# A change to a kernel

A Trainium2 kernel in raw Bass. Each change is traced through the code before it is run; then its result is given, and at the end why.

## The inputs

The reference program's inputs, by name, type and shape:

~~~text
x: float32 [4, 256, 256]
ctx_2048: float32 [4, 256, 256]
mask_BxSxS2_ff0: float32 [4, 256, 256]
L0_attn_Wqkv: float32 [256, 2560]
L0_attn_Wo: float32 [2048, 256]
L0_xattn_wq: float32 [256, 256]
L0_xattn_bq: float32 [256]
L0_xattn_wk: float32 [256, 256]
L0_xattn_bk: float32 [256]
L0_xattn_wv: float32 [256, 256]
L0_xattn_bv: float32 [256]
L0_xattn_wo: float32 [256, 256]
L0_xattn_bo: float32 [256]
L0_ffn_Wr: float32 [16, 256]
L0_ffn_br: float32 [16]
L0_ffn_W1: float32 [1024, 256]
L0_ffn_W2: float32 [256, 1024]
~~~

## The kernel

This version passes the check below. Parts that the changes do not touch are left out, as marked.

~~~python
from contextlib import ExitStack
import numpy as np
import concourse.bass as bass
from concourse import mybir
F32 = mybir.dt.float32
F32R = mybir.dt.float32r
BF16 = mybir.dt.bfloat16
ACT = mybir.ActivationFunctionType
ALU = mybir.AluOpType
AX_X = mybir.AxisListType.X
P = 128
B, T, C = 4, 256, 256
TT = T // P
CK = C // P
NH, NKV, HD = 16, 2, 128
PAIRS = NH // 2
QUADS = NH // 4
SCALE = 0.08838834764831845
SOFTCAP = 30.0
XH, XD = 16, C // 16
XPAIRS = XH // 2
XW = 2 * XD
NBLK, BLK, TOPK = 16, 64, 4
HID = NBLK * BLK
HT = HID // P
EPS_LN, EPS_Q, QMAX = 1e-5, 1e-8, 127.0
ROUND = 12582912.0
NBANK = 7
NEAR = 3
CONSTS = 12
PIECES = 5
PW = (NH + 2 * NKV) * HD // PIECES
def attention_ops(b):
    ops = [("split_x", b, 0), ("rot", b, 0), ("val", b, 0)]
    for s in range(PAIRS + 6):
        if s < PAIRS:
            ops.append(("rot", b, s + 1))
        j = s - 2
        if 0 <= j < PAIRS:
            ops.append(("near", b, j))
            if j % 2:
                ops.append(("far", b, j // 2))
        j = s - 4
        if 0 <= j < PAIRS:
            ops += [("mix", b, 2 * j), ("mix", b, 2 * j + 1)]
        if 0 <= j - 1 < PAIRS:
            ops.append(("turn", b, j - 1))
        if 0 <= j - 2 < PAIRS:
            ops.append(("proj", b, j - 2))
    ops.append(("norm1", b, 0))
    return ops
def rest_ops(b):
    ops = [("ctx", b, 0), ("ctx", b, 1), ("quant_x", b, 0), *(("turn_k", b, i) for i in range(QUADS)),
           ("turn_x", b, 0), ("query", b, 0), ("turn_q", b, 0)]
    for hp in range(XPAIRS + 1):
        if hp < XPAIRS:
            ops.append(("xscore", b, hp))
        if hp % 2 == 0 and hp + 2 < XPAIRS:
            ops.append(("turn_q", b, hp // 2 + 1))
        if hp >= 1:
            ops += [("turn_p", b, 2 * hp - 2), ("turn_p", b, 2 * hp - 1)]
            if hp % 2 == 0:
                ops.append(("xmix", b, hp // 2 - 1))
    ops += [("turn_o", b, 0), ("turn_o", b, 1), ("quant_o", b, 0), ("turn_ox", b, 0), ("outproj", b, 0),
            ("turn_z", b, 0), ("route", b, 0), ("turn_r", b, 0), ("turn_m", b, 0),
            ("hidden", b, 0), ("ffn", b, 0)]
    return ops
def merge(first, second):
    out, j = [], 0
    for i, op in enumerate(first):
        out.append(op)
        until = (i + 1) * len(second) // len(first)
        out += second[j:until]
        j = until
    return out
def make_plan():
    plan = []
    for op in attention_ops(0):
        kind, _, i = op
        if kind == "rot" and i == 0:
            plan += [("piece", 0, 0), ("piece", 0, 1)]
        if kind == "rot" and i % 2 and i < PAIRS - 1:
            plan.append(("piece", 0, (i + 3) // 2))
        if kind == "proj" and i == 0:
            plan += [("prep", 0, 0), ("prep", 0, 1)]
        plan.append(op)
    for b in range(B - 1):
        plan += merge(attention_ops(b + 1), rest_ops(b))
    return plan + rest_ops(B - 1)
BANKS = {"rot": 1, "val": 1, "near": 1, "far": 1, "mix": 1, "turn": 1, "ctx": 1, "turn_x": 1, "query": 1,
         "turn_k": 1, "turn_q": 1, "xscore": 2, "turn_p": 1, "xmix": 1, "turn_o": 1, "turn_ox": 1,
         "outproj": 1, "turn_z": 1, "route": 1, "turn_r": 1, "turn_m": 1, "hidden": HT, "ffn": 1,
         "prep": 2}
PER = {"x_hi": 1, "x_lo": 1, "roped": 3 * (PAIRS + 1), "rotated": PAIRS + 1, "values": 1,
       "capped": PAIRS + QUADS, "expd": PAIRS + QUADS, "causal": PAIRS + QUADS, "attn_rec": NH,
       "attn": NH, "attn_T": PAIRS, "projected": PAIRS,
       "ln1": 8, "ln2": 11, "ln3": 8, "rstd1": 1, "rstd2": 1, "rstd3": 1,
       "kv": 8, "quant_y": 7, "quant_o": 7, "y_T": 1, "query": 5, "k_T": QUADS, "q_T": QUADS,
       "xmasked": 5 * XPAIRS, "xexp": 4 * XPAIRS, "probs_T_even": XPAIRS, "probs_T_odd": XPAIRS,
       "xout": QUADS, "xattn": 2 * TT, "o_T": 1, "z_T": 1, "logits": 1, "route": 11, "route_exp": 1,
       "mask_T": 1, "gelu": HT // 2, "masked": HT // 2, "stored": 16}
def build_decoder(nc, x, xT, ctxT, mask, wqkv, wo, wkvT, xwq, xwo, xbias, wrT, br, w1T, w2T,
                  cos, sin, ident, out):
    plan = make_plan()
    where = {}
    n_uses = 0
    for kind, b, i in plan:
        for k in range(BANKS.get(kind, 0)):
            where[kind, b, i, k] = n_uses
            n_uses += 1
    used = sorted(where, key=where.get)
    with ExitStack() as ctx:
        def sb(name, shape, dt=F32, parts=P):
            return ctx.enter_context(nc.sbuf_tensor(name, [parts, *shape], dt))
        def sem(name):
            return ctx.enter_context(nc.semaphore(name))
        banks = [ctx.enter_context(nc.psum_tensor(f"bank{i}", [P, 512], F32)) for i in range(NBANK)]
        acc = ctx.enter_context(nc.psum_tensor("acc", [P, TT, C], F32))
        stage = sb("stage", [3, CK, PW])
# ... lines 120 to 137 left out
        xT_s, x_s = sb("xT_s", [CK, T]), sb("x_s", [TT, C])
        x_hi, x_lo = sb("x_hi", [CK, T], F32R), sb("x_lo", [CK, T], F32R)
# ... lines 140 to 160 left out
        q_tmp = sb("q_tmp", [TT, C])
# ... lines 162 to 171 left out
        rank = sb("rank", [TT, NBLK])
# ... lines 173 to 183 left out
        filled = sem("filled")
        x_in, xtok_in, ctx_in, mask_in = sem("x_in"), sem("xtok_in"), sem("ctx_in"), sem("mask_in")
        piece_in = [sem(f"piece_in{i}") for i in range(PIECES)]
        tables_in, wkv_in, xw_in, xbias_in = sem("tables_in"), sem("wkv_in"), sem("xw_in"), sem("xbias_in")
# ... lines 188 to 192 left out
        def count(name, b, i=0):
            return b * PER[name] + i + 1
        def wait_for(eng, name, b, i=0):
            if b >= 0:
                eng.wait_ge(sig[name], count(name, b, i))
        def bank(kind, b, i=0, k=0):
            return banks[where[kind, b, i, k] % NBANK]
        def wait_filled(eng, kind, b, i=0, k=0):
            if b >= 0:
                eng.wait_ge(filled, where[kind, b, i, k] + 1)
        tiles = [(k, i) for k, b_, i in attention_ops(0) if k in ("near", "far")]
        tile_at = {t: n for n, t in enumerate(tiles)}
        def released(key):
            kind, b, i, k = key
            table = {
                "rot": ("roped", 3 * i + 2), "val": ("values", 0),
                "near": ("capped", tile_at.get(("near", i))), "far": ("capped", tile_at.get(("far", i))),
                "mix": ("attn", i), "turn": ("attn_T", i), "ctx": ("kv", 4 * i + 1), "turn_x": ("y_T", 0),
                "query": ("query", 1), "turn_k": ("k_T", i), "turn_q": ("q_T", i),
                "xscore": ("xmasked", 5 * i + 2 * k + 1),
                "turn_p": ("probs_T_odd" if i % 2 else "probs_T_even", i // 2), "xmix": ("xout", i),
                "turn_o": ("xattn", 2 * i + 1), "turn_ox": ("o_T", 0), "outproj": ("ln2", 1),
                "turn_z": ("z_T", 0), "route": ("logits", 0), "turn_r": ("route", 1), "turn_m": ("mask_T", 0),
                "hidden": ("gelu" if k % 2 == 0 else "masked", k // 2), "ffn": ("ln3", 0),
            }
            if kind == "prep":
                return (xw_T_done if k == 0 else xw_scale_done), i + 1
            name, n = table[kind]
            return sig[name], count(name, b, n)
        block = ctx.enter_context(nc.Block())
        @block.sync
        def _(sp):
            rows = lambda a: a.rearrange("(k p) n -> p k n", p=P)
            order = [PIECES - 1, *range(PIECES - 1)]
            def load_x(b):
                if b >= 1:
                    wait_for(sp, "x_lo", b - 1)
                sp.dma_start(xT_s[:], rows(xT[b])).then_inc(x_in, 16)
            def load_tokens(b):
                wait_for(sp, "ln1", b - 1, 7)
                sp.dma_start(x_s[:], rows(x[b])).then_inc(xtok_in, 16)
            def load_context(b):
                wait_filled(sp, "ctx", b - 1, 1)
                sp.dma_start(ctx_s[:], rows(ctxT[b])).then_inc(ctx_in, 16)
            def load_mask(b):
                wait_for(sp, "xmasked", b - 1, 5 * XPAIRS - 2)
                sp.dma_start(mask_s[:], rows(mask[b])).then_inc(mask_in, 16)
            load_x(0)
            sp.dma_start(stage[:, 0], rows(wqkv[:, order[0] * PW:(order[0] + 1) * PW])).then_inc(piece_in[0], 16)
            sp.dma_start(cos_s[:], cos).then_inc(tables_in, 16)
            sp.dma_start(sin_s[:], sin).then_inc(tables_in, 16)
            sp.dma_start(ident_s[:], ident).then_inc(tables_in, 16)
            for n, c in enumerate(order[1:], start=1):
                if n >= 3:
                    sp.wait_ge(piece_lo, n - 2)
                sp.dma_start(stage[:, n % 3], rows(wqkv[:, c * PW:(c + 1) * PW])).then_inc(piece_in[n], 16)
            sp.dma_start(wo_s[:], rows(wo)).then_inc(wo_in, 16)
            load_tokens(0)
            for w, a in enumerate((xwq, xwo)):
                sp.dma_start((z, y1)[w][:], rows(a)).then_inc(xw_in, 16)
            sp.dma_start(bias_s[:].rearrange("p a c -> p (a c)"), xbias.partition_broadcast(P)).then_inc(xbias_in, 16)
            sp.dma_start(wkv_s[:], rows(wkvT)).then_inc(wkv_in, 16)
            load_context(0)
            load_mask(0)
            load_x(1)
            sp.dma_start(w1_s[:], rows(w1T)).then_inc(ffn_in, 16)
            sp.dma_start(w2_s[:], rows(w2T)).then_inc(ffn_in, 16)
            sp.dma_start(wr_s[:], rows(wrT)).then_inc(route_in, 16)
            sp.dma_start(br_s[:], br).then_inc(route_in, 16)
            for b in range(B):
                if b + 1 < B:
                    load_tokens(b + 1)
                    load_context(b + 1)
                    if b + 2 < B:
                        load_x(b + 2)
                    load_mask(b + 1)
                wait_for(sp, "ln3", b, 7)
                sp.dma_start(rows(out[b]), y3).then_inc(sig["stored"], 16)
            sp.wait_ge(sig["stored"], 16 * B)
        @block.tensor
        def _(pe):
            mm, transpose = nc.tensor.matmul, nc.tensor.transpose
            def claim(kind, b, i=0, k=0):
                n = where[kind, b, i, k]
                if n >= NBANK:
                    pe.wait_ge(*released(used[n - NBANK]))
                return banks[n % NBANK]
            def three_pass(ps, lhs, rhs, k, last):
                for n, (i, j) in enumerate(((0, 0), (0, 1), (1, 0))):
                    ins = mm(ps, lhs[i], rhs[j], start=(k == 0 and n == 0), stop=(last and n == 2))
                return ins
            def rot(b, i):
                ps = claim("rot", b, i)
                wait_for(pe, "x_lo", b)
                pe.wait_ge(piece_lo, 1 if i == 0 else 2 + (i - 1) // 2)
                for m in range(2):
                    c0 = (NH + m if i == 0 else 2 * i - 2 + m) * HD
                    for k in range(CK):
                        w = [a[:, k, c0:c0 + HD] for a in (wq_hi, wq_lo)]
                        ins = three_pass(ps[:, m * T:(m + 1) * T], w, [x_hi[:, k, :], x_lo[:, k, :]], k, k == CK - 1)
                ins.then_inc(filled, 1)
            def val(b):
                ps = claim("val", b)
                wait_for(pe, "x_lo", b)
                c0 = (NH + NKV) * HD
                for t in range(TT):
                    for k in range(CK):
                        xk = [a[:, k, t * P:(t + 1) * P] for a in (x_hi, x_lo)]
                        w = [a[:, k, c0:c0 + NKV * HD] for a in (wq_hi, wq_lo)]
                        ins = three_pass(ps[:, t * C:(t + 1) * C], xk, w, k, k == CK - 1)
                ins.then_inc(filled, 1)
            def near(b, j):
                ps = claim("near", b, j)
                wait_for(pe, "rotated", b, j + 1)
                mm(ps[:, :], k_T[:, j // 4, 0:P], q_T[:, j % 4].rearrange("p h q -> p (h q)"),
                   start=True, stop=True).then_inc(filled, 1)
            def far(b, i):
                ps = claim("far", b, i)
                wait_for(pe, "rotated", b, 2 * i + 2)
                s = (2 * i) % 4
                mm(ps[:].rearrange("p (h q) -> p h q", h=4), k_T[:, i // 2, P:T],
                   q_T[:, s:s + 2, :, P:T].rearrange("p a h q -> p (a h) q"),
                   start=True, stop=True).then_inc(filled, 1)
            def mix(b, i):
                j, t = divmod(i, 2)
                ps = claim("mix", b, i)
                wait_for(pe, "values", b)
                wait_for(pe, "causal", b, tile_at["near", j])
                if t:
                    wait_for(pe, "causal", b, tile_at["far", j // 2])
                for m in range(2):
                    o = ps[:, m * (HD + 1):(m + 1) * (HD + 1)]
# ... lines 325 to 329 left out
                ins.then_inc(filled, 1)
            def turn(b, j):
                ps = claim("turn", b, j)
                wait_for(pe, "attn", b, 2 * j + 1)
                for m in range(2):
                    for t in range(TT):
                        ins = transpose(ps[:, m * T + t * P:m * T + (t + 1) * P], a_s[:, j % 2, t, m, :], ident_s[:])
                ins.then_inc(filled, 1)
            def proj(b, j):
                wait_for(pe, "attn_T", b, j)
                if j == 0:
                    wait_for(pe, "ln1", b - 1, 0)
                    if b == 0:
                        pe.wait_ge(wo_in, 16)
                for t in range(TT):
                    for m in range(2):
                        ins = mm(acc[:, t, :], a_T[:, j % 2, m, t * P:(t + 1) * P], wo_s[:, 2 * j + m, :],
                                 start=(j == 0 and t == 0 and m == 0), stop=(j == PAIRS - 1 and m == 1),
                                 skip_group_check=True)
                ins.then_inc(sig["projected"], 1)
            def prep(i):
                ps = claim("prep", 0, i, 0)[:].bitcast(BF16)
                pe.wait_ge(quant_w, 7 * (i + 1))
# ... lines 353 to 362 left out
            def context(b, t):
                ps = claim("ctx", b, t)
                pe.wait_ge(ctx_in, 16 * (b + 1))
                pe.wait_ge(wkv_in, 16)
                for k in range(CK):
                    ins = mm(ps[:, :], ctx_s[:, k, t * P:(t + 1) * P], wkv_s[:, k, :], start=(k == 0), stop=(k == CK - 1))
                ins.then_inc(filled, 1)
            def turn_ints(kind, b, signal):
                ps = claim(kind, b)[:].bitcast(BF16)
                wait_for(pe, signal, b, 6)
                for k in range(CK):
                    for t in range(TT):
                        ins = transpose(ps[:, k * T + t * P:k * T + (t + 1) * P], q_int[:, t, k * P:(k + 1) * P],
                                        identb_s[:])
                ins.then_inc(filled, 1)
            def int_product(kind, b, signal, w):
                ps = claim(kind, b)
                wait_for(pe, signal, b)
                if b == 0:
                    pe.wait_ge(xw_T_done, w + 1)
                for t in range(TT):
                    for k in range(CK):
                        ins = mm(ps[:, t * C:(t + 1) * C], q_intT[:, k, t * P:(t + 1) * P], xw_T[:, w, k, :],
                                 start=(k == 0), stop=(k == CK - 1))
                ins.then_inc(filled, 1)
            def stack(kind, b, i):
                ps = claim(kind, b, i)
                if kind == "turn_k":
                    wait_for(pe, "kv", b, 7)
                else:
                    wait_for(pe, "query", b, 4)
                for m in range(2):
                    for t in range(TT):
                        a = parts[:, t, 4 * i + 2 * m:4 * i + 2 * m + 2].rearrange("p h l c -> p (h l c)")
                        ins = transpose(ps[:, m * T + t * P:m * T + (t + 1) * P], a.bitcast(F32), ident_s[:])
                ins.then_inc(filled, 1)
            def xscore(b, hp):
                ps = [claim("xscore", b, hp, m) for m in range(2)]
                wait_for(pe, "k_T", b, hp // 2)
                wait_for(pe, "q_T", b, hp // 2)
                s, m2 = (hp // 2) % 2, hp % 2
                for t in range(TT):
                    for m in range(2):
                        r = slice(64 * m, 64 * m + 64)
                        ins = mm(ps[m][:, t * T:(t + 1) * T], qS[r, s, m2, t * P:(t + 1) * P], kS[r, hp // 2, m2, :],
                                 start=True, stop=True)
                        if t == TT - 1:
                            ins.then_inc(filled, 1)
            def turn_p(b, h):
                ps = claim("turn_p", b, h)
                hp, m = divmod(h, 2)
                wait_for(pe, "xexp", b, 4 * hp + 2 * m + 1)
                for k in range(TT):
                    for t in range(TT):
                        ins = transpose(ps[:, k * T + t * P:k * T + (t + 1) * P],
                                        xs[:, hp % 2, 2 * m + t, k * P:(k + 1) * P], ident_s[:])
                ins.then_inc(filled, 1)
            def xmix(b, g):
                ps = claim("xmix", b, g)
                wait_for(pe, "probs_T_even", b, 2 * g + 1)
                wait_for(pe, "probs_T_odd", b, 2 * g + 1)
                wait_for(pe, "kv", b, 5)
                for k in range(TT):
                    for m in range(4):
                        ins = mm(ps[XW * m:XW * (m + 1), 0:T], xv_s[:, k, 4 * g + m, :], xp_T[:, m // 2, m % 2, k, :],
                                 start=(k == 0), stop=(k == TT - 1))
                ins.then_inc(filled, 1)
            def turn_o(b, t):
                ps = claim("turn_o", b, t)
                wait_for(pe, "xout", b, QUADS - 1)
                for g in range(QUADS):
                    ins = transpose(ps[:, g * P:(g + 1) * P], xo_T[:, g, t * P:(t + 1) * P], ident_s[:])
                ins.then_inc(filled, 1)
            def turn_z(b):
                ps = claim("turn_z", b)
                wait_for(pe, "ln2", b, 10)
                for k in range(CK):
                    for t in range(TT):
                        ins = transpose(ps[:, k * T + t * P:k * T + (t + 1) * P], z[:, t, k * P:(k + 1) * P], ident_s[:])
                ins.then_inc(filled, 1)
            def route(b):
                ps = claim("route", b)
                wait_for(pe, "z_T", b)
                if b == 0:
                    pe.wait_ge(route_in, 32)
                for k in range(CK):
                    ins = mm(ps[0:NBLK, 0:T], wr_s[:, k, :], z_T[:, k, :], start=(k == 0), stop=(k == CK - 1))
                ins.then_inc(filled, 1)
            def turn_r(b):
                ps = claim("turn_r", b)
                wait_for(pe, "logits", b)
                for t in range(TT):
                    ins = transpose(ps[:, t * NBLK:(t + 1) * NBLK], lg_T[:, t * P:(t + 1) * P],
                                    ident_s[0:NBLK, 0:NBLK])
                ins.then_inc(filled, 1)
            def turn_m(b):
                ps = claim("turn_m", b)[:].bitcast(BF16)
                wait_for(pe, "route", b, 10)
                for t in range(TT):
                    ins = transpose(ps[0:NBLK, t * P:(t + 1) * P], keep[:, t, :], identb_s[:])
                ins.then_inc(filled, 1)
            def hidden(b):
                if b == 0:
                    pe.wait_ge(ffn_in, 32)
                for i in range(HT // 2):
# ... lines 468 to 477 left out
                    ins.then_inc(filled, 1)
            def ffn(b):
                ps = claim("ffn", b)
                wait_for(pe, "masked", b, HT // 2 - 1)
                for t in range(TT):
                    for n in range(HT):
                        ins = mm(ps[:, t * C:(t + 1) * C], g_T[:, n, t * P:(t + 1) * P], w2_s[:, n, :],
                                 start=(n == 0), stop=(n == HT - 1))
                ins.then_inc(filled, 1)
            pe.wait_ge(tables_in, 48)
            pe.wait_ge(consts_set, CONSTS)
            for kind, b, i in plan:
# ... lines 490 to 509 left out
                elif kind == "query":
                    int_product(kind, b, "y_T", 0)
                elif kind in ("turn_k", "turn_q"):
                    stack(kind, b, i)
                elif kind == "xscore":
                    xscore(b, i)
                elif kind == "turn_p":
                    turn_p(b, i)
                elif kind == "xmix":
                    xmix(b, i)
                elif kind == "turn_o":
                    turn_o(b, i)
                elif kind == "turn_ox":
                    turn_ints(kind, b, "quant_o")
                elif kind == "outproj":
                    int_product(kind, b, "o_T", 1)
                elif kind == "turn_z":
                    turn_z(b)
                elif kind == "route":
                    route(b)
                elif kind == "turn_r":
                    turn_r(b)
                elif kind == "turn_m":
                    turn_m(b)
                elif kind == "hidden":
                    hidden(b)
                elif kind == "ffn":
                    ffn(b)
        @block.scalar
        def _(act):
            activation, copy = nc.scalar.activation, nc.scalar.copy
            def evacuate(dst, src, kind, b, i, k, name):
                wait_filled(act, kind, b, i, k)
                copy(dst, src).then_inc(sig[name], 1)
            def split_piece(n):
                act.wait_ge(piece_in[n], 16)
                c = PIECES - 1 if n == 0 else n - 1
                copy(wq_hi[:, :, c * PW:(c + 1) * PW], stage[:, n % 3]).then_inc(piece_hi, 1)
            def split_x(b):
                act.wait_ge(x_in, 16 * (b + 1))
                wait_filled(act, "rot", b - 1, PAIRS)
                copy(x_hi[:], xT_s[:]).then_inc(sig["x_hi"], 1)
            def val(b):
                wait_filled(act, "val", b)
                wait_filled(act, "mix", b - 1, NH - 1)
                copy(v_s[:, :, :, 0:HD], bank("val", b)[:].rearrange("p (t g d) -> p t g d", t=TT, g=NKV))\
                    .then_inc(sig["values"], 1)
            def score(kind, b, i):
                n = tile_at[kind, i]
                if kind == "near":
                    dst = p_near[:, i % NEAR].rearrange("p h q -> p (h q)")
                    prev = (b, 2 * (i - NEAR) + 1) if i >= NEAR else (b - 1, 2 * range(i, PAIRS, NEAR)[-1] + 1)
                else:
                    dst = p_far[:, i % 2].rearrange("p h q -> p (h q)")
                    prev = (b, 4 * (i - 2) + 3) if i >= 2 else (b - 1, 4 * (i + QUADS - 2) + 3)
                wait_filled(act, "mix", *prev)
                wait_filled(act, kind, b, i)
                activation(dst, bank(kind, b, i)[:], ACT.Tanh, scale=SCALE / SOFTCAP).then_inc(sig["capped"], 1)
                wait_for(act, "capped", b, n)
                activation(dst, dst, ACT.Exp, scale=SOFTCAP).then_inc(sig["expd"], 1)
            def turn(b, j):
                if j < 2:
                    wait_for(act, "projected", b - 1, PAIRS - 2 + j)
                else:
                    wait_for(act, "projected", b, j - 2)
                evacuate(a_T[:, j % 2].rearrange("p h q -> p (h q)"), bank("turn", b, j)[:], "turn", b, j, 0, "attn_T")
            def prep(i):
                act.wait_ge(filled, where["prep", 0, i, 0] + 1)
                copy(xw_T[:, i].rearrange("p k c -> p (k c)"), bank("prep", 0, i, 0)[:].bitcast(BF16)[:, 0:CK * C])\
                    .then_inc(xw_T_done, 1)
            def stack(kind, b, i, dst, slots, name):
                if i >= slots:
                    wait_filled(act, "xscore", b, 2 * (i - slots) + 1, 1)
                else:
                    wait_filled(act, "xscore", b - 1, 2 * (i - slots + QUADS) + 1, 1)
                evacuate(dst[:, i % slots].rearrange("p a q -> p (a q)"), bank(kind, b, i)[:], kind, b, i, 0, name)
            def xexp(b, hp):
                for n in range(4):
                    wait_for(act, "xmasked", b, 5 * hp + 4)
                    activation(xs[:, hp % 2, n, :], xs[:, hp % 2, n, :], ACT.Exp, bias=xneg[:, hp % 2, n:n + 1])\
                        .then_inc(sig["xexp"], 1)
            def turn_p(b, h):
                if h % 2 == 0:
                    g = h // 4
                    wait_filled(act, "xmix", b if g else b - 1, g - 1 if g else QUADS - 1)
                    evacuate(xp_T[:, (h // 2) % 2, 0].rearrange("p k q -> p (k q)"), bank("turn_p", b, h)[:],
                             "turn_p", b, h, 0, "probs_T_even")
            def route_exp(b):
                wait_for(act, "route", b, 1)
                activation(prob[:], r_in[:], ACT.Exp).then_inc(sig["route_exp"], 1)
            def hidden(b):
                wait_filled(act, "ffn", b - 1)
                for i in range(HT // 2):
                    wait_filled(act, "hidden", b, 0, 2 * i)
                    activation(g_T[:, 2 * i:2 * i + 2, :].rearrange("p t n -> p (t n)"),
                               bank("hidden", b, 0, 2 * i)[:], ACT.Gelu).then_inc(sig["gelu"], 1)
            for kind, b, i in plan:
                if kind == "split_x":
# ... lines 608 to 632 left out
                elif kind == "xmix":
                    wait_filled(act, "turn_o", b - 1, 1)
                    evacuate(xo_T[:, i, :], bank(kind, b, i)[:, 0:T], kind, b, i, 0, "xout")
                elif kind == "turn_z":
                    wait_filled(act, "hidden", b - 1, 0, HT - 1)
                    evacuate(z_T[:].rearrange("p k q -> p (k q)"), bank(kind, b)[:], kind, b, 0, 0, "z_T")
                elif kind == "route":
                    wait_filled(act, kind, b)
                    activation(lg_T[:], bank(kind, b)[0:NBLK, 0:T], ACT.Identity, bias=br_s[:])\
                        .then_inc(sig["logits"], 1)
# ... lines 643 to 649 left out
        def _(dve):
            v = nc.vector
            def steps(semaphore, base):
                n = [base]
                def do(ins):
                    ins.then_inc(semaphore, 1)
                    n[0] += 1
                def done():
                    dve.wait_ge(semaphore, n[0])
                return do, done
            def split_piece(n):
                dve.wait_ge(piece_hi, n + 1)
                c = PIECES - 1 if n == 0 else n - 1
                cols = slice(c * PW, (c + 1) * PW)
                v.tensor_tensor(wq_lo[:, :, cols], stage[:, n % 3], wq_hi[:, :, cols].bitcast(F32), ALU.subtract)\
                    .then_inc(piece_lo, 1)
            def split_x(b):
                wait_for(dve, "x_hi", b)
                v.tensor_tensor(x_lo[:], xT_s[:], x_hi[:].bitcast(F32), ALU.subtract).then_inc(sig["x_lo"], 1)
            def rope(b, i):
                ps = bank("rot", b, i)[:].rearrange("p (h q) -> p h q", h=2)
# ... lines 671 to 673 left out
                if i == 0:
                    wait_filled(dve, "far", b - 1, QUADS - 1)
                    dst = k_T[:]
                else:
                    j = i - 1
                    wait_filled(dve, "far", *((b, (j - 4) // 2) if j >= 4 else (b - 1, (j + PAIRS - 4) // 2)))
                    dst = q_T[:, j % 4]
                wait_filled(dve, "rot", b, i)
                c, s = (a[:].unsqueeze(1).to_broadcast([P, 2, T]) for a in (cos_s, sin_s))
                v.tensor_tensor(dst, ps, c, ALU.mult).then_inc(sig["roped"], 1)
# ... lines 684 to 686 left out
                v.tensor_tensor(t[upper], ps[lower], s[lower], ALU.mult).then_inc(sig["roped"], 1)
            def mix(b, i):
                j, t = divmod(i, 2)
                wait_filled(dve, "mix", b, i)
                if j < 2:
                    wait_filled(dve, "turn", b - 1, PAIRS - 2 + j)
                else:
                    wait_filled(dve, "turn", b, j - 2)
                ps = bank("mix", b, i)[:, 0:2 * (HD + 1)].rearrange("p (h d) -> p h d", h=2)
                rec = a_rec[:, i % 2, :].unsqueeze(2)
# ... lines 697 to 700 left out
            def layer_norm(n, b, do, done, h, y):
# ... lines 702 to 710 left out
                for t in range(TT):
                    do(v.tensor_scalar(y[:, t, :], h[:, t, :], moments[n][:, t, 0:1], rstd[n][:, t:t + 1],
                                       ALU.subtract, ALU.mult))
            def norm1(b):
                wait_for(dve, "projected", b, PAIRS - 1)
                dve.wait_ge(xtok_in, 16 * (b + 1))
                do, done = steps(sig["ln1"], b * PER["ln1"])
                do(v.tensor_tensor(x_s[:], acc[:], x_s[:], ALU.add))
                wait_for(dve, "ln2", b - 1, 3)
                layer_norm(0, b, do, done, x_s, y1)
            def quantise(src, do, done):
                do(v.tensor_reduce(q_amax[:], src[:], AX_X, ALU.max, apply_absolute_value=True))
                done()
                do(v.tensor_scalar(q_scale[:], q_amax[:], 1.0 / QMAX, EPS_Q, ALU.mult, ALU.max))
                done()
                do(v.reciprocal(q_rs[:], q_scale[:]))
                done()
                for t in range(TT):
                    do(v.tensor_scalar(q_tmp[:, t, :], src[:, t, :], q_rs[:, t:t + 1], QMAX, ALU.mult, ALU.min))
                done()
                do(v.tensor_scalar(q_tmp[:], q_tmp[:], -QMAX, ROUND, ALU.max, ALU.add))
                done()
                do(v.tensor_scalar(q_int[:], q_tmp[:], ROUND, None, ALU.subtract))
            def prep(i):
                src = (z, y1)[i]
                dve.wait_ge(xw_in, 32)
                do, done = steps(quant_w, 7 * i)
                if i:
                    dve.wait_ge(filled, where["prep", 0, 0, 1] + 1)
                quantise(src, do, done)
                done()
                for o in range(CK):
                    v.tensor_scalar(q_tmp[:, o, 0:P], ident_s[:], q_scale[:, o:o + 1], None, ALU.mult)\
                        .then_inc(scale_diag, 1)
                factor = XD ** -0.5 if i == 0 else 1.0
                dve.wait_ge(filled, where["prep", 0, i, 1] + 1)
                v.tensor_scalar(xw_scale[:, i, :], bank("prep", 0, i, 1)[:, 0:C], factor, None, ALU.mult)\
                    .then_inc(xw_scale_done, 1)
                if i == 0:
                    dve.wait_ge(xbias_in, 16)
                    v.tensor_scalar(bias_s[:, 0, :], bias_s[:, 0, :], factor, None, ALU.mult).then_inc(bias_scaled, 1)
            def context(b, t):
                do, done = steps(sig["kv"], b * PER["kv"] + 4 * t)
                wait_filled(dve, "ctx", b, t)
                if t == 0:
                    wait_filled(dve, "xmix", b - 1, QUADS - 1)
                    wait_filled(dve, "turn_q", b - 1, QUADS - 1)
                    if b == 0:
                        dve.wait_ge(xbias_in, 16)
                        dve.wait_ge(filled, where["prep", 0, 1, 1] + 1)
                ps = bank("ctx", b, t)
                do(v.tensor_tensor(q_tmp[:, t, :], ps[:, 0:C], bias_s[:, 1, :], ALU.add))
                do(v.tensor_tensor(xv_s[:, t, :, 0:XD], ps[:, C:2 * C].rearrange("p (h c) -> p h c", h=XH),
                                   bias_s[:, 2, :].rearrange("p (h c) -> p h c", h=XH), ALU.add))
                done()
                k = q_tmp[:, t, :].rearrange("p (h c) -> p h c", h=XH).unsqueeze(2).to_broadcast([P, XH, 2, XD])
                do(v.tensor_copy(parts[:, t, :, 0:4:2, :], k))
                done()
                do(v.tensor_tensor(parts[:, t, :, 1:4:2, :], k, parts[:, t, :, 0:4:2, :].bitcast(F32), ALU.subtract))
            def quant_x(b):
                wait_filled(dve, "turn_ox", b - 1)
                if b == 0:
                    dve.wait_ge(filled, where["prep", 0, 1, 0] + 1)
                do, done = steps(sig["quant_y"], b * PER["quant_y"])
                wait_for(dve, "ln1", b, 7)
                quantise(y1, do, done)
            def dequantise(ps, w, do):
                for t in range(TT):
                    do(v.scalar_tensor_tensor(q_tmp[:, t, :], ps[:, t * C:(t + 1) * C], q_scale[:, t:t + 1],
                                              xw_scale[:, w, :], ALU.mult, ALU.mult))
            def query(b):
                wait_filled(dve, "query", b)
                if b == 0:
                    dve.wait_ge(xw_scale_done, 2)
                    dve.wait_ge(bias_scaled, 1)
                do, done = steps(sig["query"], b * PER["query"])
                dequantise(bank("query", b), 0, do)
                done()
                do(v.tensor_tensor(q_tmp[:], q_tmp[:], bias_s[:, 0:1, :].to_broadcast([P, TT, C]), ALU.add))
                done()
                wait_filled(dve, "turn_k", b, QUADS - 1)
                q = q_tmp[:].rearrange("p t (h c) -> p (t h) c", h=XH).unsqueeze(2).to_broadcast([P, TT * XH, 2, XD])
                qp = parts[:].rearrange("p t h l c -> p (t h) l c")
                do(v.tensor_copy(qp[:, :, 0:2, :], q))
                done()
                do(v.tensor_tensor(qp[:, :, 2:4, :], q, qp[:, :, 0:2, :].bitcast(F32), ALU.subtract))
            def xscore(b, hp):
                do, done = steps(sig["xmasked"], b * PER["xmasked"] + 5 * hp)
                if hp >= 2:
                    wait_filled(dve, "turn_p", b, 2 * hp - 3)
                else:
                    wait_filled(dve, "turn_p", b - 1, 2 * (hp + XPAIRS) - 3)
                if hp == 0:
                    dve.wait_ge(mask_in, 16 * (b + 1))
                s = hp % 2
                for m in range(2):
                    wait_filled(dve, "xscore", b, hp, m)
                    for t in range(TT):
                        n = 2 * m + t
                        do(v.tensor_tensor_reduce(out=xs[:, s, n, :], in0=bank("xscore", b, hp, m)[:, t * T:(t + 1) * T],
                                                  in1=mask_s[:, t, :], scale=1.0, scalar=-3.0e38, op0=ALU.add,
                                                  op1=ALU.max, accum_out=xmax[:, s, n:n + 1]))
                done()
                do(v.tensor_scalar(xneg[:, s, :], xmax[:, s, :], -1.0, None, ALU.mult))
            def turn_p(b, h):
                if h % 2:
                    g = h // 4
                    wait_filled(dve, "xmix", b if g else b - 1, g - 1 if g else QUADS - 1)
                    wait_filled(dve, "turn_p", b, h)
                    v.tensor_copy(xp_T[:, (h // 2) % 2, 1].rearrange("p k q -> p (k q)"), bank("turn_p", b, h)[:])\
                        .then_inc(sig["probs_T_odd"], 1)
            def turn_o(b, t):
                wait_filled(dve, "turn_o", b, t)
                ps = bank("turn_o", b, t)[:].rearrange("p (h w) -> p h w", w=XW)
                rec = xrec[:, t, :].unsqueeze(2)
                v.reciprocal(rec, ps[:, :, XD:XD + 1]).then_inc(sig["xattn"], 1)
                wait_for(dve, "xattn", b, 2 * t)
                v.tensor_tensor(q_tmp[:, t, :].rearrange("p (h c) -> p h c", h=XH), ps[:, :, 0:XD],
                                rec.to_broadcast([P, XH, XD]), ALU.mult).then_inc(sig["xattn"], 1)
            def quant_o(b):
                do, done = steps(sig["quant_o"], b * PER["quant_o"])
                wait_for(dve, "xattn", b, 2 * TT - 1)
                wait_for(dve, "query", b, 4)
                quantise(q_tmp, do, done)
            def outproj(b):
                wait_filled(dve, "outproj", b)
                do, done = steps(sig["ln2"], b * PER["ln2"])
                dequantise(bank("outproj", b), 1, do)
                done()
                do(v.tensor_tensor(q_tmp[:], q_tmp[:], bias_s[:, 3:4, :].to_broadcast([P, TT, C]), ALU.add))
                done()
                do(v.tensor_tensor(q_tmp[:], q_tmp[:], y1[:], ALU.add))
                wait_filled(dve, "turn_z", b - 1)
                wait_for(dve, "ln3", b - 1, 0)
                layer_norm(1, b, do, done, q_tmp, z)
            def router(b):
                do, done = steps(sig["route"], b * PER["route"])
                wait_filled(dve, "turn_r", b)
                ps = bank("turn_r", b)[:, 0:TT * NBLK].rearrange("p (t n) -> p t n", t=TT)
                wide = lambda a: a[:].unsqueeze(2).to_broadcast([P, TT, NBLK])
# ... lines 851 to 873 left out
                done()
                wait_filled(dve, "turn_m", b - 1)
                do(v.tensor_scalar(keep[:], rank[:], TOPK - 0.5, None, ALU.is_lt))
            def hidden(b):
                for i in range(HT // 2):
                    g = g_T[:, 2 * i:2 * i + 2, :].rearrange("p t n -> p (t n)")
                    wait_for(dve, "gelu", b, i)
                    wait_filled(dve, "hidden", b, 0, 2 * i + 1)
                    v.tensor_tensor(g, g, bank("hidden", b, 0, 2 * i + 1)[:], ALU.mult).then_inc(sig["masked"], 1)
            def ffn(b):
                wait_filled(dve, "ffn", b)
                do, done = steps(sig["ln3"], b * PER["ln3"])
                do(v.tensor_tensor(h3.rearrange("p t c -> p (t c)"), bank("ffn", b)[:],
                                   z[:].rearrange("p t c -> p (t c)"), ALU.add))
                if b:
                    dve.wait_ge(sig["stored"], 16 * b)
                layer_norm(2, b, do, done, h3, y3)
# ... lines 891 to 927 left out
        def _(pool):
            g = nc.gpsimd
            def constants():
                def select(out, pattern, base, channel, op):
                    g.affine_select(out=out, in_=out, compare_op=op, fill=0.0, base=base, pattern=pattern,
                                    channel_multiplier=channel).then_inc(consts_set, 1)
                g.memset(ones[:], 1.0).then_inc(consts_set, 1)
                g.memset(half[:], -0.5).then_inc(consts_set, 1)
                g.memset(v_s[:, :, :, HD:HD + 1], 1.0).then_inc(consts_set, 1)
                g.memset(xv_s[:, :, :, XD:XD + 1], 1.0).then_inc(consts_set, 1)
                g.memset(xv_s[:, :, :, XD + 1:XW], 0.0).then_inc(consts_set, 1)
                g.memset(identb_s[:], 1.0).then_inc(consts_set, 1)
                g.memset(pick_s[:], 1.0).then_inc(consts_set, 1)
                g.memset(before_s[:], 1.0).then_inc(consts_set, 1)
                pool.wait_ge(consts_set, 8)
                select(identb_s[:], [[-1, P]], 0, 1, ALU.is_equal)
                select(before_s[:], [[1, NBLK], [-1, NBLK]], 0, 0, ALU.is_gt)
                select(pick_s[:], [[P, HT], [1, P]], 0, -BLK, ALU.is_ge)
                pool.wait_ge(consts_set, 11)
                select(pick_s[:], [[-P, HT], [-1, P]], BLK - 1, BLK, ALU.is_ge)
            def rotate(b, i):
                n = b * (PAIRS + 1) + i
                dst = k_T[:] if i == 0 else q_T[:, (i - 1) % 4]
                wait_for(pool, "roped", b, 3 * i + 2)
                g.tensor_tensor(dst, dst, rope_t[:, n % 2], ALU.add).then_inc(sig["rotated"], 1)
            def causal(kind, b, i):
                wait_for(pool, "expd", b, tile_at[kind, i])
                p, heads = (p_near[:, i % NEAR, :, 0:P], 2) if kind == "near" else (p_far[:, i % 2], 4)
                g.affine_select(out=p, in_=p, compare_op=ALU.is_ge, fill=0.0, base=0,
                                pattern=[[0, heads], [1, P]], channel_multiplier=-1).then_inc(sig["causal"], 1)
            def inverse_root(n, b, name, step):
                wait_for(pool, name, b, step)
                g.tensor_tensor(rstd[n][:], var_eps[n][:], half[:], ALU.pow).then_inc(sig[f"rstd{n + 1}"], 1)
            constants()
            pool.wait_ge(consts_set, CONSTS)
            for kind, b, i in plan:
                if kind == "rot":
                    rotate(b, i)
                elif kind in ("near", "far"):
                    causal(kind, b, i)
                elif kind == "norm1":
                    inverse_root(0, b, "ln1", 5)
                elif kind == "outproj":
                    inverse_root(1, b, "ln2", 8)
                elif kind == "ffn":
                    inverse_root(2, b, "ln3", 5)
def rope_tables():
    freq = (np.float32(1.0) / np.float32(10000.0) ** (np.arange(0, HD, 2, dtype=np.float32) / np.float32(HD)))
    angle = np.outer(freq.astype(np.float32), np.arange(T, dtype=np.float32)).astype(np.float32)
    cos, sin = np.cos(angle), np.sin(angle)
    return np.concatenate([cos, cos]), np.concatenate([sin, -sin])
def kernel(**inputs):
# ... lines 980 to 1004 left out
    args = [nc.dram_tensor(k, v.shape, mybir.dt.from_np(v.dtype), kind="ExternalInput").ap() for k, v in arrays.items()]
    out = nc.dram_tensor("out_y", (B, T, C), F32, kind="ExternalOutput").ap()
# ... lines 1007 to 1010 left out
~~~

## The check

Each version is built for the chip and then run in the instruction-level simulator with its race detector on. The run must end, and the outputs must be finite and agree with the reference within bounds. A version can fail by a data race, a semaphore race, a deadlock, NaN or inf, wrong values, a read of memory that it has not written, or a refusal by the build. The simulator fills memory that was never written with NaN and refuses most reads of bytes that still belong to an earlier tile.

## Change 1, to the kernel above

~~~diff
--- before.py
+++ after.py
@@ -47,11 +47,10 @@
             ops.append(("turn", b, j - 1))
         if 0 <= j - 2 < PAIRS:
             ops.append(("proj", b, j - 2))
-    ops.append(("norm1", b, 0))
-    return ops
-def rest_ops(b):
-    ops = [("ctx", b, 0), ("ctx", b, 1), ("quant_x", b, 0), *(("turn_k", b, i) for i in range(QUADS)),
-           ("turn_x", b, 0), ("query", b, 0), ("turn_q", b, 0)]
+    return ops + [("norm1", b, 0)]
+def cross_ops(b):
+    ops = [("ctx", b, 0), ("ctx", b, 1), *(("turn_k", b, i) for i in range(QUADS)),
+           ("quant_x", b, 0), ("turn_x", b, 0), ("query", b, 0), ("turn_q", b, 0)]
     for hp in range(XPAIRS + 1):
         if hp < XPAIRS:
             ops.append(("xscore", b, hp))
@@ -61,32 +60,74 @@
             ops += [("turn_p", b, 2 * hp - 2), ("turn_p", b, 2 * hp - 1)]
             if hp % 2 == 0:
                 ops.append(("xmix", b, hp // 2 - 1))
-    ops += [("turn_o", b, 0), ("turn_o", b, 1), ("quant_o", b, 0), ("turn_ox", b, 0), ("outproj", b, 0),
-            ("turn_z", b, 0), ("route", b, 0), ("turn_r", b, 0), ("turn_m", b, 0),
-            ("hidden", b, 0), ("ffn", b, 0)]
-    return ops
-def merge(first, second):
-    out, j = [], 0
-    for i, op in enumerate(first):
-        out.append(op)
-        until = (i + 1) * len(second) // len(first)
-        out += second[j:until]
-        j = until
-    return out
+    return ops + [("turn_o", b, 0), ("turn_o", b, 1), ("quant_o", b, 0), ("turn_ox", b, 0), ("outproj", b, 0)]
+def network_ops(b):
+    return [(kind, b, 0) for kind in ("turn_z", "route", "turn_r", "turn_m", "hidden", "ffn")]
+LENGTH = {"rot": 1.3, "val": 1.3, "near": 0.9, "far": 0.9, "mix": 0.65, "proj": 1.75, "ctx": 1.75,
+          "xmix": 1.0, "route": 1.0, "hidden": 7.5, "ffn": 6.9, "split_x": 0.0, "norm1": 0.0, "quant_x": 0.0,
+          "quant_o": 0.0, "piece": 0.0}
+def sources(op):
+    kind, b, i = op
+    table = {
+        "rot": [("split_x", b, 0, 2.0)],
+        "near": [("rot", b, i + 1, 5.0)],
+        "far": [("rot", b, 2 * i + 2, 5.0)],
+        "mix": [("near", b, i // 2, 3.5), ("far", b, i // 4, 3.5)] if i % 2 else [("near", b, i // 2, 3.5)],
+        "turn": [("mix", b, 2 * i + 1, 1.5)],
+        "proj": [("turn", b, i, 1.5)],
+        "norm1": [("proj", b, PAIRS - 1, 0.5), ("outproj", b - 1, 0, 6.0)],
+        "ctx": [("outproj", b - 1, 0, 3.0) if b else ("prep", 0, 1, 5.0)],
+        "turn_k": [("ctx", b, 1, 5.0)],
+        "quant_x": [("norm1", b, 0, 5.0)],
+        "turn_x": [("quant_x", b, 0, 3.5)],
+        "query": [("turn_x", b, 0, 1.5)],
+        "turn_q": [("query", b, 0, 5.0)],
+        "xscore": [("turn_q", b, i // 2, 1.5)],
+        "turn_p": [("xscore", b, i // 2, 5.5)],
+        "xmix": [("turn_p", b, 4 * i + 3, 1.5)],
+        "turn_o": [("xmix", b, QUADS - 1, 1.0)],
+        "quant_o": [("turn_o", b, 1, 1.5)],
+        "turn_ox": [("quant_o", b, 0, 3.0)],
+        "outproj": [("turn_ox", b, 0, 1.5), ("ffn", b - 1, 0, 1.0)],
+        "turn_z": [("outproj", b, 0, 6.5)],
+        "route": [("turn_z", b, 0, 1.5)],
+        "turn_r": [("route", b, 0, 1.0)],
+        "turn_m": [("turn_r", b, 0, 6.5)],
+        "hidden": [("turn_m", b, 0, 0.5)],
+        "ffn": [("hidden", b, 0, 2.0)],
+    }
+    return [((k, at, n), late) for k, at, n, late in table.get(kind, []) if at >= 0]
 def make_plan():
-    plan = []
+    first = []
     for op in attention_ops(0):
         kind, _, i = op
         if kind == "rot" and i == 0:
-            plan += [("piece", 0, 0), ("piece", 0, 1)]
+            first += [("piece", 0, 0), ("piece", 0, 1)]
         if kind == "rot" and i % 2 and i < PAIRS - 1:
-            plan.append(("piece", 0, (i + 3) // 2))
-        if kind == "proj" and i == 0:
-            plan += [("prep", 0, 0), ("prep", 0, 1)]
+            first.append(("piece", 0, (i + 3) // 2))
+        if kind == "turn" and i == PAIRS - 1:
+            first += [("prep", 0, 0), ("prep", 0, 1)]
+        first.append(op)
+    streams = [[op for b in range(B) for op in network_ops(b)],
+               [op for b in range(B) for op in cross_ops(b)],
+               first + [op for b in range(1, B) for op in attention_ops(b)]]
+    end, plan, now = {}, [], 0.0
+    heads = streams[2]
+    for b in range(B - 1):
+        heads.remove(("norm1", b, 0))
+        heads.insert(heads.index(("val", b + 1, 0)) + 1, ("norm1", b, 0))
+    while any(streams):
+        ready = []
+        for rank, ops in enumerate(streams):
+            if ops and all(source in end for source, _ in sources(ops[0])):
+                at = max([end[source] + late for source, late in sources(ops[0])], default=0.0)
+                ready.append((max(at, now), rank))
+        at, rank = min(ready)
+        op = streams[rank].pop(0)
+        now = at + LENGTH.get(op[0], 0.45)
+        end[op] = now
         plan.append(op)
-    for b in range(B - 1):
-        plan += merge(attention_ops(b + 1), rest_ops(b))
-    return plan + rest_ops(B - 1)
+    return plan
 BANKS = {"rot": 1, "val": 1, "near": 1, "far": 1, "mix": 1, "turn": 1, "ctx": 1, "turn_x": 1, "query": 1,
          "turn_k": 1, "turn_q": 1, "xscore": 2, "turn_p": 1, "xmix": 1, "turn_o": 1, "turn_ox": 1,
          "outproj": 1, "turn_z": 1, "route": 1, "turn_r": 1, "turn_m": 1, "hidden": HT, "ffn": 1,
@@ -224,10 +265,6 @@
         def _(sp):
             rows = lambda a: a.rearrange("(k p) n -> p k n", p=P)
             order = [PIECES - 1, *range(PIECES - 1)]
-            def load_x(b):
-                if b >= 1:
-                    wait_for(sp, "x_lo", b - 1)
-                sp.dma_start(xT_s[:], rows(xT[b])).then_inc(x_in, 16)
             def load_tokens(b):
                 wait_for(sp, "ln1", b - 1, 7)
                 sp.dma_start(x_s[:], rows(x[b])).then_inc(xtok_in, 16)
@@ -237,7 +274,7 @@
             def load_mask(b):
                 wait_for(sp, "xmasked", b - 1, 5 * XPAIRS - 2)
                 sp.dma_start(mask_s[:], rows(mask[b])).then_inc(mask_in, 16)
-            load_x(0)
+            sp.dma_start(xT_s[:], rows(xT[0])).then_inc(x_in, 16)
             sp.dma_start(stage[:, 0], rows(wqkv[:, order[0] * PW:(order[0] + 1) * PW])).then_inc(piece_in[0], 16)
             sp.dma_start(cos_s[:], cos).then_inc(tables_in, 16)
             sp.dma_start(sin_s[:], sin).then_inc(tables_in, 16)
@@ -254,7 +291,6 @@
             sp.dma_start(wkv_s[:], rows(wkvT)).then_inc(wkv_in, 16)
             load_context(0)
             load_mask(0)
-            load_x(1)
             sp.dma_start(w1_s[:], rows(w1T)).then_inc(ffn_in, 16)
             sp.dma_start(w2_s[:], rows(w2T)).then_inc(ffn_in, 16)
             sp.dma_start(wr_s[:], rows(wrT)).then_inc(route_in, 16)
@@ -263,8 +299,6 @@
                 if b + 1 < B:
                     load_tokens(b + 1)
                     load_context(b + 1)
-                    if b + 2 < B:
-                        load_x(b + 2)
                     load_mask(b + 1)
                 wait_for(sp, "ln3", b, 7)
                 sp.dma_start(rows(out[b]), y3).then_inc(sig["stored"], 16)
@@ -554,6 +588,9 @@
                 wait_filled(act, "mix", b - 1, NH - 1)
                 copy(v_s[:, :, :, 0:HD], bank("val", b)[:].rearrange("p (t g d) -> p t g d", t=TT, g=NKV))\
                     .then_inc(sig["values"], 1)
+                if b + 1 < B:
+                    wait_for(act, "x_lo", b)
+                    act.dma_start(xT_s[:], xT[b + 1].rearrange("(k p) n -> p k n", p=P)).then_inc(x_in, 16)
             def score(kind, b, i):
                 n = tile_at[kind, i]
                 if kind == "near":
@@ -753,6 +790,7 @@
                 do, done = steps(sig["kv"], b * PER["kv"] + 4 * t)
                 wait_filled(dve, "ctx", b, t)
                 if t == 0:
+                    wait_for(dve, "ln2", b - 1, 10)
                     wait_filled(dve, "xmix", b - 1, QUADS - 1)
                     wait_filled(dve, "turn_q", b - 1, QUADS - 1)
                     if b == 0:
@@ -773,6 +811,7 @@
                     dve.wait_ge(filled, where["prep", 0, 1, 0] + 1)
                 do, done = steps(sig["quant_y"], b * PER["quant_y"])
                 wait_for(dve, "ln1", b, 7)
+                wait_for(dve, "kv", b, 7)
                 quantise(y1, do, done)
             def dequantise(ps, w, do):
                 for t in range(TT):
~~~

### Trace

1. Hunks in order.
 - `attention_ops` returns the same list. `rest_ops` is split into `cross_ops` (the four `turn_k` now before `quant_x`) and `network_ops`; `merge` is gone.
 - `make_plan` becomes a greedy merge of three streams. `prep` moves from before `proj` 0 to before `turn` 7. `norm1(b)` moves behind `val(b+1)` for b=0..2. This changes every `where` index, hence the order of the seven banks and the `filled` counts.
 - SP loses `load_x`; only xT[0] remains there.
 - ACT `val` gains `wait_for(act, "x_lo", b)` and a DMA into `xT_s` with `x_in` +16.
 - DVE `context` gains a wait on `ln2` of b-1, step 10.
 - DVE `quant_x` gains a wait on `kv` step 7.

2. Does the plan builder terminate? At the start, `turn_z(0)` lacks `outproj(0)` and `ctx(0)` lacks `prep` 1, so stream 2 runs alone through `prep` 1. After that `ctx(0)` can start. `quant_x(0)` needs `norm1(0)`, which follows `split_x(1)`, `rot(1,0)`, `val(1)`; `norm1(0)` has only `proj(0,7)` as a source, since `if at >= 0` drops `outproj(-1)`. Later `norm1(1)` needs `outproj(0)`; cross(0) can reach it because `norm1(0)` is placed. `outproj(1)` needs `ffn(0)`, reachable from `outproj(0)`. `norm1(3)` stays at the end and needs `outproj(2)`. `ready` is never empty while a stream has entries. `heads` is the same list as `streams[2]`, so the removals and inserts take effect.

3. Deadlock through the banks: `claim` waits on `released(used[n - NBANK])`, an earlier use. If every engine walks `plan` and waits only on ops before its own place, or on earlier steps of the op it is in, no cycle exists. Cross-stream waits must be checked.
 - DVE `outproj(b)` waits `turn_z(b-1)` and `ln3(b-1,0)`: the source `("ffn", b - 1, 0, 1.0)` puts both earlier.
 - DVE `norm1(b)` waits `ln2(b-1,3)`: the source `outproj(b-1)` covers it.
 - PE `proj(b+1,0)` waits `ln1(b,0)`: `norm1(b)` stands behind `val(b+1)`, well before `proj(b+1,0)`.
 - Pool waits `ln1` step 5 in `norm1(b)`. Before it stands `rotate(b+1,0)`, fed by a DVE rope that also precedes `norm1(b)`.
 - `hidden` takes 8 uses over 7 banks; its last claim meets its own k=0, released by `gelu` 0. The claim lines are left out, and the op itself is unaltered.

4. SP is not in the plan, so its sequence needs its own walk. Loop b=0: `ln1(0,7)`, `ctx(0,1)`, `xmasked(0,38)`, then `ln3(0,7)` and store 0. Loop b=1: tokens 2 wait `ln1(1,7)`, context 2 waits `ctx(1,1)`, mask 2, then `ln3(1,7)`. Does `norm1(2)` come before `ffn(0)` on DVE, so that `xtok_in` 48 never arrives? `norm1(2)` follows `outproj(1)`, which follows `ffn(0)`; store 0 can go out first. `ctx(2)` needs `ctx_in` 48, also issued after store 0, and stands behind `outproj(1)`. `ffn(1)` waits `stored` 16; SP's own waits up to store 0 name only ops of batch 0, and the loads of batch 1 stand before it. For b=3, `stored` 48 needs store 2, whose preceding loads need `ln1(2)`, `ctx(2)` and `xmasked(2)`. No circle.

5. The moved load. `split_x(0)` on ACT waits `x_in` 16. `val(0)` waits `x_lo` count 1, then issues the load of xT[1]. Readers of `xT_s` are ACT's `x_hi` copy and DVE's subtract; DVE waited `x_hi`, so `x_lo` = 1 implies both are finished. `split_x(1)` waits 32, `split_x(3)` waits 64; `if b + 1 < B` gives loads at b=0,1,2, so the total is 16 + 48 = 64. Only one DMA on `x_in` is in flight at any time, so the Trainium skill's warning (page "DMA: Bandwidth & Descriptors") about two in-flight DMAs filling one count does not apply. SP and ACT are both HWDGE issuers, and the transfer is a plain F32 copy. That page also advises a dedicated semaphore that is 0 at first DMA use; `x_in` carries only this stream, though its second issuer finds 16 on it. No printed line makes that a fault.

6. Overwriting of `x_hi` and `x_lo`: ACT waits `rot(b-1,8)` filled, which PE issues after `val(b-1)`; matmuls complete in program order. DVE writes `x_lo` after `x_hi`. These waits are unaltered.

7. `q_tmp`, now that `ctx(b)` can directly follow `outproj(b-1)`: the latter's last readers are the layer norm scalings, `ln2` steps 9 and 10 of `PER["ln2"] = 11`. The new wait demands (b-1)·11+11, exactly the last one. Its increments come from DVE's own earlier op, with `rstd2` from Pool's `outproj`, also earlier. For b=0 the helper skips, and `where["prep", 0, 1, 1] + 1` covers PE's reading of the diagonal.

8. `quant_x` after `turn_k`: `kv` step 7 is the last of `PER["kv"] = 8` and is DVE's reader of `q_tmp`. PE reads `parts` for `turn_k` while `quantise` writes `q_tmp` and `q_int`, which are different buffers. `query` rewrites `parts` only after `wait_filled(dve, "turn_k", b, QUADS - 1)`. `q_int` was last read by `turn_ox(b-1)`, waited; for b=0, by `prep` 1's bank 0, waited.

9. `y1` across the late `norm1`: `quant_x(b)` needs `ln1(b,7)` and the residual add is `ln2(b,3)`. `norm1(b+1)` writes `y1` after `ln2(b,3)`: steps 0,1 dequantise, 2 bias, 3 residual, so the count is right. In batch 0 `y1` holds xwo until `prep(1)` has quantised it and run `done()`; `norm1(0)` follows. `x_s` is reloaded only after `ln1(b,7)`.

10. `z` while network(b) overlaps cross(b+1): `outproj(b+1)` overwrites `z` after `turn_z(b)` filled and `ln3(b,0)`, the residual reader. `z_T` is rewritten after `hidden(b-1)` bank 7 filled, `g_T` after `ffn(b-1)`, and `keep` after `turn_m(b-1)`. `h3` is rewritten by `ffn(b)` after `ln3(b-1,7)` read it. The old plan put `norm1(b+1)` and its `xtok_in` between them. Is the order lost? Between them DVE runs `outproj(b)`, whose `done()` waits drain later instructions of the strict FIFO, so the read is over.

11. `acc`: `norm1(b)` adds from it, and PE restarts it in `proj(b+1,0)` after `ln1(b,0)`. Work of `rot(b+1,0)` and `val(b+1)` in between uses ring banks, not `acc`.

12. `prep` later: `xw_in` loads are issued unconditionally by SP once `piece_lo` allows. `prep(1)` waits bank (0,1) filled before reusing `q_tmp`. `ctx(0)` has `prep` 1 as source. PE's middle of `prep` is left out; its inputs are unaffected by the move.

13. Left-out lines: where `h3`, `y3`, `r_in` and `prob` live is not printed. If one of them shared bytes with a cross buffer, the overlap of network(b) with cross(b+1) would expose it; no printed line says so. Layer norm's inner lines index `moments[n]` and `rstd[n]` by norm, and rstd2's last readers are waited in `context`.

14. Weighing: no wait points forward in the plan, the SP sequence closes, and counts 64, (b-1)·11+11 and `kv` 7 agree. The riskiest new access is ACT's DMA into `xT_s`, closed by `wait_for(act, "x_lo", b)`. Next is the rewrite of `q_tmp` in `context`, closed by `wait_for(dve, "ln2", b - 1, 10)`. The forecast is a pass, with the remaining doubt on unseen aliases.

Verdict before the run: it passes the check (chance of passing: 87 in 100).

### Result

The version passed the check.

## Why change 1 passed

A near version failed with a data race:

~~~text
RaceCondition: Single-core race (core 0)
WRITE(q_tmp) without proper synchronization with prior op READ(q_tmp) which is DVE instruction #279, but this WRITE is only synchronized with DVE instructions through #278.
Prior Instruction I-4582 : DVE TensorScalarPtr wait:S[rstd2]>=1 out=[dt.float32@z_set:[[512, 128], [1, 256]]] in=[dt.float32@q_tmp_set:[[512, 128], [1, 256]], dt.float32@moments2_set:[[4, 128], [1, 1]], dt.float32@rstd2_set:[[2, 128], [1, 1]]] op0=AluOpType.subtract reverse0=False op1=AluOpType.mult reverse1=False apply_transpose=False is_tensor_scalar_addr=False is_scalar_tensor_tensor=False is_tensor_tensor_scan=False negate_second_output=False  update:S[ln2]++1
[cut]
~~~

From that version to this one:

~~~diff
--- before.py
+++ after.py
@@ -791,4 +791,5 @@
                 wait_filled(dve, "ctx", b, t)
                 if t == 0:
+                    wait_for(dve, "ln2", b - 1, 10)
                     wait_filled(dve, "xmix", b - 1, QUADS - 1)
                     wait_filled(dve, "turn_q", b - 1, QUADS - 1)
@@ -811,4 +812,5 @@
                 do, done = steps(sig["quant_y"], b * PER["quant_y"])
                 wait_for(dve, "ln1", b, 7)
+                wait_for(dve, "kv", b, 7)
                 quantise(y1, do, done)
             def dequantise(ps, w, do):
~~~

The most exposed place is `q_tmp` where `ctx(b)` can follow `outproj(b-1)` directly in the new plan. The sources give `ctx` 3.0 after `outproj` but `turn_z` 6.5.

`layer_norm(1, b, do, done, q_tmp, z)` ends with two scalings that read `q_tmp` (`ln2` steps 9 and 10) and has no printed `done()` after them. `context` then writes `q_tmp[:, t, :]`.

The near version's prior instruction writes `z`, reads `q_tmp` and carries `wait:S[rstd2]>=1`. Pool raises `rstd2` after `ln2` step 8, so "only synchronized ... through #278" likely means step 8, and #279 is likely the t=0 scaling. The later write is not named; it is likely the `ctx` bias add of batch 1.

`wait_for(dve, "ln2", b - 1, 10)` asks for (b-1)·11+11 and covers both scalings. In the old kernel, `rest_ops` ran `route` and the rest of the network before the next `ctx`, and the router has a `done()`.

The other added line, `wait_for(dve, "kv", b, 7)`, is not isolated by any run. The `done()` waits inside `quantise` already follow `kv` 7 on the same FIFO before `q_tmp` is written.

The rule is the message's: the write must be synchronized with the prior read. Whether the near version would harm a chip is not run.

The trace in hindsight. The forecast was right. One statement in step 1 is false: the new plan does not change every `where` index. Up to the old place of `prep`, before `proj` 0, batch 0 runs in the same order, so those uses keep their indices and banks. Nothing in the verdict rests on it. Step 7 decided it: the last readers of `q_tmp` are `ln2` steps 9 and 10, and the added wait reaches (b-1)·11+11, and the near version's message names one of that pair. Recounted and right: `x_in` 16 + 48 = 64, `ln2` step 3 as the residual add, `kv` 7 as the last of 8, and eight `hidden` uses over seven banks. Step 8 rests the move of `quant_x` on the `kv` wait; the `done()` waits in `quantise` give that order as well. Steps 3, 12 and 13 touch left-out lines of `hidden`, `prep` and the buffer declarations. The pass settles step 13's doubt about unseen aliases for the simulated run only.

To carry over. When a reordered plan lets one stage directly follow another on the same engine, find the shared scratch buffer's last readers and check that the next writer stands behind a wait for their final count or for a later compute instruction of that engine, or behind an explicit drain, not only behind a wait for an earlier step that another engine's signal happens to cover.
